# A change to a kernel

A Trainium2 kernel in raw Bass. Each change is traced through the code before it is run; then its result is given, and at the end why.

## The inputs

From the reference program:

~~~python
kernel_name = 'mk_seq_preln_d2_jaxref_r8_7bec94'
~~~

The reference program's inputs, by name, type and shape:

~~~text
L0_attn_hidden_states: float32 [2, 512, 256]
L0_attn_k_cache: float32 [2, 512, 16, 16]
L0_attn_v_cache: float32 [2, 512, 16, 16]
L0_attn_cos: float32 [2, 512, 16]
L0_attn_sin: float32 [2, 512, 16]
L0_attn_Wq: float32 [256, 256]
L0_attn_Wk: float32 [256, 256]
L0_attn_Wv: float32 [256, 256]
L0_attn_Wo: float32 [256, 256]
L0_attn_Wg: float32 [256, 256]
L0_attn_Wb: float32 [256, 16]
L0_attn_conv_wq: float32 [256, 4]
L0_attn_conv_wk: float32 [256, 4]
L0_attn_conv_wv: float32 [256, 4]
L0_attn_norm_w: float32 [16]
L0_ffn_gate_w: float32 [8, 256]
L0_ffn_expert_fc1: float32 [8, 176, 256]
L0_ffn_expert_fc2: float32 [8, 176, 256]
L0_ffn_expert_proj: float32 [8, 256, 176]
L0_ffn_shared_fc1: float32 [704, 256]
L0_ffn_shared_fc2: float32 [704, 256]
L0_ffn_shared_proj: float32 [256, 704]
L0_ffn_shared_gate_w: float32 [1, 256]
L1_attn_Wqkv: float32 [256, 2560]
L1_attn_Wo: float32 [2048, 256]
L1_ffn_gate_w: float32 [16, 256]
L1_ffn_w_gate: float32 [16, 176, 256]
L1_ffn_w_up: float32 [16, 176, 256]
L1_ffn_w_down: float32 [16, 256, 176]
~~~

## The kernel

This version passes the check below. Parts that the changes do not touch are left out, as marked.

~~~python
from contextlib import ExitStack
import numpy as np
import concourse.bass as bass
from concourse import mybir
P = 128
BATCH, SEQ, DIM = 2, 512, 256
TOK = BATCH * SEQ
NT = TOK // P
KD = DIM // P
HALF = TOK // 2
EPS = 1e-5
H0, D0, CONV = 16, 16, 4
# ... lines 13 to 41 left out
    def by(self, instruction, k=1):
        self.n += k
        return instruction.then_inc(self.sem, k)
def build(nc, io):
    ctx = ExitStack()
    with ctx:
# ... lines 48 to 51 left out
        bank = [ctx.enter_context(nc.psum_tensor(f"bank{i}", [P, 512], F32)) for i in range(8)]
# ... lines 53 to 85 left out
        class Norm:
# ... lines 87 to 107 left out
            def act_turn(self, act, half):
                for k in range(KD):
                    q = half * KD + k
                    act.wait_ge(ln_tp, q + 1)
                    nc.scalar.copy(xnT[:, k, half * HALF:(half + 1) * HALF], bank[q][:]).then_inc(ln_xT, 1)
# ... lines 113 to 120 left out
        norm = Norm()
        rest = make_rest(nc, io, sem, sb, arena, bank, dict(
            x_sb=x_sb, xn=xn, xnw=xnw, xnT=xnT, ident=ident, causal_t=causal_t, stats=stats, mv=mv, std=std, rstd=rstd,
            eps_ln=eps_ln, warm=warm, rw=rw, tri=tri, w0=w0, s_xres=s_xres, s_const=s_const, n_const=n_const,
            ln_st=ln_st, ln_mv=ln_mv, ln_rs=ln_rs, ln_std=ln_std, ln_xn=ln_xn, ln_tp=ln_tp, ln_xT=ln_xT))
        attn0 = make_attn0(nc, io, sem, sb, arena, bank, rest, dict(
            warm=warm, xnT=xnT, xn=xn, ident=ident, headmask=headmask, w0=w0, wo0=wo0, conv_w=conv_w, norm_w=norm_w,
            x_sb=x_sb, s_xres=s_xres, s_wk=s_wk, s_wr=s_wr, s_cst=s_cst, n_cst=32, s_id=s_id, s_const=s_const,
            n_const=n_const, ln_xT=ln_xT, ln_xn=ln_xn, norm=norm))
        block = ctx.enter_context(nc.Block())
        @block.sync
        def _(sp):
            for j in range(2):
                sp.dma_start(x_sb[:, 2 * j:2 * j + 2, :], io["x"][:, 2 * j:2 * j + 2, :]).then_inc(s_x[j].sem, 16)
            sp.dma_start(ident[:], io["ident"]).then_inc(s_id.sem, 16)
            for j in range(2, 4):
                sp.dma_start(x_sb[:, 2 * j:2 * j + 2, :], io["x"][:, 2 * j:2 * j + 2, :]).then_inc(s_x[j].sem, 16)
            sp.dma_start(w0[:, 0:2], io["w0"][:, 0:2]).then_inc(s_wk.sem, 16)
            sp.dma_start(headmask[:], io["headmask"]).then_inc(s_cst.sem, 16)
            sp.dma_start(conv_w[:], io["conv_w"]).then_inc(s_cst.sem, 16)
            sp.wait_ge(s_id.sem, 16)
            sp.dma_start(w0[:, 2:5], io["w0"][:, 2:5]).then_inc(s_wr.sem, 16)
            for dst, name in consts:
                sp.dma_start(dst[:], io[name]).then_inc(s_const.sem, 16)
            attn0.sp(sp)
            rest.sp(sp, attn0)
        @block.gpsimd
        def _(pool):
            pool.memset(eps_ln[:], EPS).then_inc(s_eps, 1)
            pool.memset(warm[:, 0:2], 0.0).then_inc(s_eps, 1)
            attn0.pool(pool)
            rest.pool(pool)
        @block.scalar
        def _(act):
            act.wait_ge(s_eps, 2)
            nc.scalar.activation(warm[:, 1:2], warm[:, 0:1], ACT.Sqrt)
            norm.act_std(act, 0)
            norm.act_turn(act, 0)
            norm.act_std(act, 1)
            attn0.act(act)
            rest.act(act, attn0)
        @block.tensor
        def _(pe):
            pe.wait_ge(s_id.sem, 16)
            norm.pe_turn(pe, 0)
            attn0.pe(pe)
            rest.pe(pe, attn0)
        @block.vector
        def _(dve):
            norm.dve(dve, s_x)
            attn0.dve(dve)
            rest.dve(dve, attn0)
def make_rest(nc, io, sem, sb, arena, bank, g):
    warm, spare = g["warm"], iter(range(2, 10))
    x_sb, xn, xnw, xnT, ident, causal_t, stats, mv, std, rstd, eps_ln, rw, tri, w0 = (
        g[n] for n in ("x_sb", "xn", "xnw", "xnT", "ident", "causal_t", "stats", "mv", "std", "rstd", "eps_ln", "rw", "tri", "w0"))
    s_xres, s_const, n_const = g["s_xres"], g["s_const"], g["n_const"]
    ln_st, ln_mv, ln_rs, ln_std, ln_xn, ln_tp, ln_xT = (
        g[n] for n in ("ln_st", "ln_mv", "ln_rs", "ln_std", "ln_xn", "ln_tp", "ln_xT"))
    def at(off, n):
        assert off + n <= ARENA
        return arena[:, off:off + n]
    sg = at(0, 1024).rearrange("p (r n) -> p r n", r=2)
    tt = at(1024, 1024).rearrange("p (r n) -> p r n", r=2)
    hh = at(2048, 1536).rearrange("p (r n) -> p r n", r=3)
    cb = at(4096, 1536).rearrange("p (r n) -> p r n", r=3)
    xnT2 = at(6144, KD * TOK).rearrange("p (k t) -> p k t", k=KD)
    NGRP, NH = BATCH * HKV, BATCH * HQ
    kT = at(10240, NGRP * SEQ).rearrange("p (g t) -> p g t", g=NGRP)
    v = at(12288, NGRP * KT * (DH + 1)).rearrange("p (g k d) -> p g k d", g=NGRP, k=KT)
    th, pr = at(14352, P_ALL), at(15632, P_ALL)
    qr, rt, ru, on, oT = (at(16912 + SEQ * i, SEQ) for i in range(5))
    cosT, sinT = at(20000, SEQ), at(20512, SEQ)
    wkv = at(21024, HKV * 2 * KD * DH).rearrange("p (g y k d) -> p g y k d", g=HKV, y=2, k=KD)
    wq = at(22048, 2 * KD * P).rearrange("p (r k n) -> p r k n", r=2, k=KD)
    wo = at(22560, 2 * DIM).rearrange("p (r n) -> p r n", r=2)
    NW = 5
    w_gu = at(35204, NW * 2 * KD * P).rearrange("p (r n) -> p r n", r=NW)
    w_dn = at(35204 + NW * 512, NW * DIM).rearrange("p (r n) -> p r n", r=NW)
    cwT = w0[:].rearrange("p t k n -> p (t k n)")[:, 0:1024].rearrange("p (r n) -> p r n", r=2)
# ... lines 201 to 212 stand in the diff
    sidx = sb("sidx", [P, 2, 2, 4], mybir.dt.int32)
    ridx = sb("ridx", [P, NB], mybir.dt.int32)
    row_a, row_b, c_lane, c_exp = sb("row_a", [P, NB]), sb("row_b", [P, NB]), sb("c_lane", [P, NB]), sb("c_exp", [P, 8])
    tab = sb("tab", [P, 2, NB], mybir.dt.int32)
    rows_in = nc.dram_tensor("rows_in", ((MOE[0][0] * CAP // P + 1) * P, DIM + 2), F32, kind="Internal").ap()
    rows_out = nc.dram_tensor("rows_out", ((NB + 2 * NT) * P, DIM), F32, kind="Internal").ap()
    class Dispatch:
        def __init__(self, base):
            E, names = MOE[0][0], {}
            for name, n in (("mk", 64), ("mks", 16), ("pos", 64), ("gp", 64), ("tk", 64), ("sf", 8), ("gf", 16), ("wk", 16),
                            ("nb", E), ("cb", E), ("ce", E), ("dl", E), ("over", E * E), ("prod", E * E),
                            ("ge", NB * E), ("ej", NB), ("cs", NB), ("row", NB)):
                names[name] = at(base, n)
                base += n
            v4 = lambda a: a.rearrange("p (r t e) -> p r t e", r=2, e=E)
            self.mk, self.pos, self.gp, self.tk = (v4(names[n]) for n in ("mk", "pos", "gp", "tk"))
            self.mks = names["mks"].rearrange("p (r e) -> p r e", r=2)
            self.sf = names["sf"].rearrange("p (k t) -> p k t", k=2)
            self.gf = names["gf"].rearrange("p (r k t) -> p r k t", r=2, k=2)
            self.wk = names["wk"].rearrange("p (r k t) -> p r k t", r=2, k=2)
            self.nb, self.cb, self.ce, self.dl = (names[n] for n in ("nb", "cb", "ce", "dl"))
            self.over, self.prod = (names[n].rearrange("p (i j) -> p i j", i=E) for n in ("over", "prod"))
            self.ge = names["ge"].rearrange("p (b e) -> p b e", e=E)
            self.ej, self.cs, self.row = (names[n] for n in ("ej", "cs", "row"))
    dp = Dispatch(4736)
    class Scratch:
        def __init__(self, s, base):
            E, NE = MOE[s][0], MOE_GATES[s]
            sizes = [4 * E, 4 * E, 12, 4 * NE, 4 * E * E, 4 * E * E]
            offs = [base + sum(sizes[:i]) for i in range(len(sizes))]
            lg, ex, sm, cw, gt, eq = (at(o, n) for o, n in zip(offs, sizes))
            v3 = lambda a, n: a.rearrange("p (t e) -> p t e", e=n)
            self.lg, self.ex, self.cw, self.sm = v3(lg, E), v3(ex, E), v3(cw, NE), sm.rearrange("p (a t) -> p a t", a=3)
            self.gt, self.eq = (a.rearrange("p (t i j) -> p t i j", t=4, i=E) for a in (gt, eq))
            self.gtf, self.eqf = gt, eq
    scr = [Scratch(0, 5472), Scratch(0, 4096), Scratch(1, 24000)]
    scr.append(scr[2])
    IT, LAST = [], []
    T0 = MOE_TILES[0] - SHARED
    AHEAD = 1
    for s in range(2):
        T = (T0, MOE_TILES[1])[s]
        for half in range(2):
            L0 = len(LAST)
            LAST += [0] * T
            whole = T if half == 0 else (AHEAD, T - 3)[s]
            its = [(i, 0, 512) for i in range(whole)] + [(i, c0, 256) for c0 in (0, 256) for i in range(whole, T)]
            for i, c0, n in its:
                LAST[L0 + i] = len(IT)
                IT.append((s, half, i, c0, n, L0 + i))
    F0H1, F0B, F0END = T0, T0 + AHEAD, 2 * T0 + T0 - AHEAD
    F1 = F0END
    F1H1, F1S, F1END = F1 + 22, F1 + 41, F1 + 47
    NL0 = 2 * T0
    assert len(IT) == F1END and IT[F0H1][1] == 1 and IT[F1][0] == 1 and IT[F1H1][1] == 1 and IT[F1S][4] == 256
    slot_of = lambda M: IT[M][5] % NW
    loads_of = lambda M: 32 * (IT[M][5] // NW + 1)
    def cuts_of(s, i):
        E, _, F, _ = MOE[s]
        cuts = sorted({0, P} | {c - i * P for c in range(F, E * F + 1, F) if 0 < c - i * P < P})
        return [(a, b, min((i * P + a) // F, MOE_GATES[s] - 1)) for a, b in zip(cuts, cuts[1:])]
    pieces = {M: cuts_of(1, IT[M][2]) for M in range(F1, F1END)}
    NBL = [16 * ((NB - j + 2) // 3) for j in range(3)]
    cb_n = {M: NBL[M % 3] + 16 * sum(len(pieces[m]) for m in range(M, F1 - 1, -3)) for M in range(F1, F1END)}
    LEAD = 3
    PAIRS = [5, 0, 4, 1]
    def ring(M):
        if M < F0B:
            return (bank[4], bank[5]) if M % 2 == 0 else (bank[0], bank[1])
        if M < F1:
            both = bank[PAIRS[(M - F0B) % 4]]
            return both[:, 0:256], both[:, 256:512]
        return (bank[2], bank[3]) if (M - F1) % 2 == 0 else (bank[4], bank[5])
    Y = [[(bank[2], bank[3]), (bank[6], bank[7])], [(bank[0], bank[1]), (bank[6], bank[7])]]
    b_x, b_gu, b_h, b_yb = bank[2], (bank[0], bank[4]), bank[3], bank[1]
    LN = [(t, 4 + t) for t in range(4)] + 2 * [(0, 1), (2, 3), (4, 5), (6, 7)]
    LN_RES = [1, 2, 3, 4, 5, 6, 7, 8, 10, 10, 12, 12]
    LN_OLD = [0, 0, 0, 0, 2, 4, 2, 4, 5, 6, 7, 8]
    LN_BANK = [bank[7], bank[7], bank[6], bank[6], bank[2], bank[3], bank[2], bank[2], bank[2], bank[2], bank[6], bank[7]]
    RT = [(0, 2, bank[6]), (0, 4, bank[6]), (1, 10, bank[2]), (1, 12, bank[6])]
# ... lines 293 to 322 left out
    s_ro = [sem(f"bl_ro{j}") for j in range(3)]
    s_ld, s_ix = [sem(f"ds_ld{e}") for e in range(2)], sem("bl_ix")
    s_bx, s_bxe, s_bg, s_bsi, s_bm, s_bt, s_bte, s_bd, s_bye = (
        sem(f"bl_{n}") for n in ("x", "xe", "g", "si", "m", "t", "te", "d", "ye"))
    cw_dram = nc.dram_tensor("cw_rows", (4, 16, HALF), F32, kind="Internal").ap()
    class Rest:
# ... lines 329 to 357 left out
        def ln_evac(self, act, e):
# ... lines 359 to 366 left out
            nc.scalar.copy(dst, src).then_inc(ln_xT, 1)
# ... lines 368 to 434 left out
        def cw_evac(self, act, r):
            s, _, bk = RT[r]
            act.wait_ge(s_ct, r - 1)
            nc.scalar.copy(cwT[0:MOE_GATES[s], r % 2, :], bk[0:MOE_GATES[s], :]).then_inc(s_cwT, 1)
# ... lines 439 to 475 left out
            for b in range(2):
                step(dve, nc.vector.tensor_reduce(xnw[:, 4 * b + 2 * r:4 * b + 2 * r + 2, DIM + 1], dp.gp[:, r, 2 * b:2 * b + 2, :],
                                                  AX.X, ALU.add))
            nc.vector.tensor_copy(sidx[:, r, :, :], dp.sf).then_inc(s_pl, 1)
            for k in range(2):
                ins = nc.vector.scalar_tensor_tensor(out=dp.tk[:, k, :, :], in0=c.lg[:], scalar=float(k), in1=c.ex[:],
                                                     op0=ALU.is_equal, op1=ALU.mult)
                s_r.by(ins)
            dve.wait_ge(s_r.sem, s_r.n)
            step(dve, nc.vector.tensor_reduce(dp.wk[:, r, :, :], dp.tk, AX.X, ALU.add))
        def block_table(self, dve):
            E, step = MOE[0][0], self.step
            bc = lambda a: a.unsqueeze(1).to_broadcast([P, E, E])
            step(dve, nc.vector.tensor_tensor(dp.over, bank[7][:, 64:64 + E].unsqueeze(2).to_broadcast([P, E, E]), bc(c_edge[:]),
                                              ALU.is_gt))
            step(dve, nc.vector.tensor_reduce(dp.nb, dp.over, AX.X, ALU.add))
            step(dve, nc.vector.tensor_tensor(dp.prod, tri[0][:].rearrange("p (i j) -> p i j", i=E), bc(dp.nb), ALU.mult))
            step(dve, nc.vector.tensor_reduce(dp.cb, dp.prod, AX.X, ALU.add))
            step(dve, nc.vector.tensor_tensor(dp.ce, dp.cb, dp.nb, ALU.add))
            row = c_row[:].unsqueeze(2).to_broadcast([P, NB, E])
            step(dve, nc.vector.tensor_tensor(dp.ge, row, dp.ce.unsqueeze(1).to_broadcast([P, NB, E]), ALU.is_ge))
            step(dve, nc.vector.tensor_reduce(dp.ej, dp.ge, AX.X, ALU.add))
            step(dve, nc.vector.tensor_tensor(dp.ge, dp.ge, dp.nb.unsqueeze(1).to_broadcast([P, NB, E]), ALU.mult))
            step(dve, nc.vector.tensor_reduce(dp.cs, dp.ge, AX.X, ALU.add))
            step(dve, nc.vector.scalar_tensor_tensor(out=dp.row, in0=dp.ej, scalar=float(CAP // P), in1=dp.cs,
                                                     op0=ALU.mult, op1=ALU.subtract))
            step(dve, nc.vector.tensor_tensor(dp.row, dp.row, c_row[:], ALU.add))
            nc.vector.tensor_scalar(tab[:, 0, :], dp.row, float(E * CAP // P), float(P), ALU.min, ALU.mult).then_inc(s_tab, 1)
            nc.vector.tensor_scalar(tab[:, 1, :], dp.ej, float(E - 1), float(WE), ALU.min, ALU.mult).then_inc(s_tab, 1)
        def block_turn(self, pe, j):
            pe.wait_ge(s_cb[j % 3], 16 * (j // 3 + 1))
            if j == 0:
                pe.wait_ge(s_sy, 1)
            else:
                pe.wait_ge(s_bxe, j)
            for k in range(KD):
                mm = nc.tensor.transpose(b_x[:, k * P:(k + 1) * P], xg[:, j % 3, k * P:(k + 1) * P], ident[:])
            mm.then_inc(s_bx, 1)
        def block_gate_up(self, pe, j, off):
            pe.wait_ge(s_bxe, j + 1)
            if j == 0:
                pe.wait_ge(s_we, n_we)
                pe.wait_ge(s_silu, F0B - 1)
            elif j == 1:
                pe.wait_ge(s_silu, F0B)
            else:
                pe.wait_ge(s_bm, j - 1)
            w = w_all[:, bass.ds(off, 2 * KD * FE)].rearrange("p (y k n) -> p k y n", y=2, k=KD)
            for k in range(KD):
                mm = nc.tensor.matmul(b_gu[j % 2][:, 0:2 * FE].rearrange("p (y n) -> p y n", y=2), xgT[:, j % 2, k, :], w[:, k, :, :],
                                      start=(k == 0), stop=(k == KD - 1))
            mm.then_inc(s_bg, 1)
        def block_hidden(self, pe, j):
            pe.wait_ge(s_bm, j + 1)
            if j == 0:
                pe.wait_ge(s_sy, 1)
            else:
                pe.wait_ge(s_bte, j)
            for q in range(2):
                mm = nc.tensor.transpose(b_h[0:HB, q * P:(q + 1) * P], bh[:, j % 2, q * HB:(q + 1) * HB], ident[:])
            mm.then_inc(s_bt, 1)
        def block_down(self, pe, j, off):
            pe.wait_ge(s_bte, j + 1)
            if j == 0:
                pe.wait_ge(s_h, F0B - 1)
            else:
                pe.wait_ge(s_bye, j)
            w = w_all[0:HB, 2 * KD * FE:][:, bass.ds(off, 2 * DIM)].rearrange("p (q n) -> p q n", q=2)
            for q in range(2):
                mm = nc.tensor.matmul(b_yb[:, 0:DIM], bhT[0:HB, j % 2, q, :], w[:, q, :], start=(q == 0), stop=(q == 1))
            mm.then_inc(s_bd, 1)
        def block_x(self, act, j):
            act.wait_ge(s_bx, j + 1)
            if j >= 2:
                act.wait_ge(s_bg, j - 1)
            nc.scalar.copy(xgT[:, j % 2, :, :], b_x[:, 0:DIM].rearrange("p (k n) -> p k n", k=KD)).then_inc(s_bxe, 1)
        def block_silu(self, act, j):
            act.wait_ge(s_bg, j + 1)
            if j >= 2:
                act.wait_ge(s_bm, j - 1)
# ... lines 556 to 564 stand in the diff
            if j >= 2:
                dve.wait_ge(s_bt, j - 1)
            nc.vector.tensor_tensor(bh[:, j % 2, :], bs[:, j % 2, :], b_gu[j % 2][:, FE:2 * FE], ALU.mult).then_inc(s_bm, 1)
        def block_h(self, dve, j):
            dve.wait_ge(s_bt, j + 1)
            if j >= 2:
                dve.wait_ge(s_bd, j - 1)
            nc.vector.tensor_copy(bhT[0:HB, j % 2, :, :], b_h[0:HB, 0:2 * P].rearrange("p (q n) -> p q n", q=2)).then_inc(s_bte, 1)
        def add_shared(self, dve, half, b):
            for l in (0, 1) if b == 0 else (2, 3):
                n = b * 4 + 2 * half + l % 2
                ins = nc.vector.scalar_tensor_tensor(out=x_sb[:, n, :], in0=Y[0][half][l // 2][:, (l % 2) * DIM:(l % 2 + 1) * DIM],
                                                     scalar=scr[half].cw[:, l, 8:9], in1=x_sb[:, n, :], op0=ALU.mult, op1=ALU.add)
            ins.then_inc(s_sy, 1)
        def add_rows(self, dve, q):
            dve.wait_ge(s_ld[q // 2], 32)
            dve.wait_ge(s_sy, 4 if q == 3 else 3 if q == 1 else 2)
            for k in range(2):
                for n in (2 * q, 2 * q + 1):
                    b, half, u = n // 4, n // 2 % 2, n % 2
                    src = (xn, xg1)[k]
                    ins = nc.vector.scalar_tensor_tensor(out=x_sb[:, n, :], in0=src[:, n, :],
                                                         scalar=dp.wk[:, half, k, 2 * b + u:2 * b + u + 1], in1=x_sb[:, n, :],
                                                         op0=ALU.mult, op1=ALU.add)
                    if k == 0:
                        s_cx.by(ins)
                if k == 0:
                    dve.wait_ge(s_cx.sem, s_cx.n)
            s_xres.by(ins)
        def load_gu(self, sp, L):
            s = 0 if L < NL0 else 1
            i = SHARED + L % T0 if s == 0 else (L - NL0) % MOE_TILES[1]
            if L >= NW:
                sp.wait_ge(s_pu, LAST[L - NW] + 1)
            sp.dma_start(w_gu[:, L % NW, :], io[f"w_gu{s}"][i]).then_inc(s_wt[L % NW], 16)
        def load_dn(self, sp, L):
            s = 0 if L < NL0 else 1
            i = SHARED + L % T0 if s == 0 else (L - NL0) % MOE_TILES[1]
            if L >= NW:
                sp.wait_ge(s_pd, LAST[L - NW] + 1)
            sp.dma_start(w_dn[:, L % NW, :], io[f"w_dn{s}"][i]).then_inc(s_wt[L % NW], 16)
        def load_cb(self, sp, M):
            s, half, i, c0, n, L = IT[M]
            if i == 0:
                sp.wait_ge(s_cwd, 16 * (half + 1))
            sp.wait_ge(s_h, M - 2)
            for a, b, e in pieces[M]:
                src = cw_dram[2 * s + half, e:e + 1, c0:c0 + n].to_broadcast([b - a, n])
                sp.dma_start(cb[a:b, M % 3, 0:n], src).then_inc(s_cb[M % 3], 16)
        def store_cw(self, sp, r):
            NE = MOE_GATES[RT[r][0]]
            sp.wait_ge(s_cwT, r - 1)
            sp.dma_start(cw_dram[r, 0:NE, :], cwT[0:NE, r % 2, :]).then_inc(s_cwd, 16)
        def sp(self, sp, attn0):
            sp.wait_ge(attn0.s_ft, 8)
            for L in range(NW):
                self.load_gu(sp, L)
                self.load_dn(sp, L)
            sp.wait_ge(attn0.s_sz, 3)
            flat = rows_in.rearrange("(p a) d -> p (a d)", p=P)
            zeros = attn0.zeros[:, 0:129].unsqueeze(1).to_broadcast([P, 26, 129])
            for q in range(5):
                sp.dma_start(flat[:, 26 * 129 * q:26 * 129 * (q + 1)].rearrange("p (a d) -> p a d", a=26), zeros).then_inc(s_zf, 16)
            sp.wait_ge(attn0.s_xyd, 16)
            sp.wait_ge(attn0.s_xy, 16)
            for i in range(SHARED):
                for a, b, e in cuts_of(0, i):
                    o = e * WE + i * P + a - e * FE
                    dst = w_all[:, e * WE:e * WE + 2 * KD * FE].rearrange("p (q n) -> p q n", n=FE)
                    sp.dma_start(dst[:, :, i * P + a - e * FE:i * P + b - e * FE],
                                 io["w_gu0"][i].rearrange("p (q n) -> p q n", n=P)[:, :, a:b]).then_inc(s_we, 16)
            back = io["w_dn0"].rearrange("i p d -> (i p) d")
            for e in range(MOE[0][0]):
                dst = w_all[0:HB, e * WE + 2 * KD * FE:(e + 1) * WE].rearrange("p (q d) -> p q d", q=2)
                sp.dma_start(dst, back[e * FE:(e + 1) * FE, :].rearrange("(q p) d -> p q d", p=HB)).then_inc(s_we, 16)
            sp.dma_start(cosT, io["cosT"]).then_inc(s_cs, 16)
            sp.dma_start(sinT, io["sinT"]).then_inc(s_cs, 16)
            sp.dma_start(wkv, io["wkv"]).then_inc(s_cs, 16)
            for h in range(2):
                sp.dma_start(wq[:, h], io["wq1"][h]).then_inc(s_wq[h], 16)
# ... lines 645 to 650 left out
            for j in range(NB):
# ... lines 652 to 655 left out
                sp.dma_start(xg[:, j % 3, :], rows_in[bass.ds(row, P), :]).then_inc(s_cb[j % 3], 16)
                if j == 2:
                    for L in range(F0B, F0B + NW - 1):
                        self.load_gu(sp, L)
                        self.load_dn(sp, L)
                if j == 5:
                    for L in range(F0B + NW - 1, NL0):
                        self.load_gu(sp, L)
                        self.load_dn(sp, L)
            for j in range(3):
                sp.wait_ge(s_ro[j], NBL[j])
            back = rows_out[NB * P:, :].rearrange("(k n p) d -> k p n d", k=2, p=P)
            for q in range(2):
                for k in range(2):
                    sp.dma_start((xn, xg1)[k][:, 4 * q:4 * q + 4, :], back[k][:, 4 * q:4 * q + 4, :]).then_inc(s_ld[q], 16)
            for n in range(NH):
                if n < NH - 2:
                    sp.wait_ge(s_q, n + 1)
                    sp.dma_start(wq[:, n % 2], io["wq1"][(n + 2) % HQ]).then_inc(s_wq[n % 2], 16)
                if 1 <= n < NH - 1:
                    sp.wait_ge(s_y, n)
                    sp.dma_start(wo[:, (n + 1) % 2], io["wo1"][(n + 1) % HQ]).then_inc(s_wo[(n + 1) % 2], 16)
                if n == 29:
                    self.store_cw(sp, 2)
                if 2 <= n < 2 + NW:
                    self.load_gu(sp, NL0 + n - 2)
                    self.load_dn(sp, NL0 + n - 2)
            for M in range(F1, F1END):
                L = M - F1 + NL0
                if M >= F1 + NW - 1 and L + 1 < len(LAST):
                    self.load_gu(sp, L + 1)
                if M >= F1 + NW and L < len(LAST):
                    self.load_dn(sp, L)
                if M == F1 + 18:
                    self.store_cw(sp, 3)
                self.load_cb(sp, M)
                if M == F1H1 + 4:
                    sp.wait_ge(s_xres.sem, 14)
                    sp.dma_start(io["out"][:, 0:4, :], x_sb[:, 0:4, :]).then_inc(s_out, 16)
            for q in range(2):
                sp.wait_ge(s_xres.sem, 15 + q)
                sp.dma_start(io["out"][:, 4 + 2 * q:6 + 2 * q, :], x_sb[:, 4 + 2 * q:6 + 2 * q, :]).then_inc(s_out, 16)
            sp.wait_ge(s_out, 48)
        def pool(self, pool):
            pool.wait_ge(s_const.sem, n_const)
            pool.memset(ones[:], 1.0).then_inc(s_one, 1)
            nc.gpsimd.iota(c_base[:], [[CAP, 8]], base=-1, channel_multiplier=0,
                           allow_small_or_imprecise_dtypes=True).then_inc(s_one, 1)
            nc.gpsimd.iota(c_edge[:], [[P, 8]], base=0, channel_multiplier=0,
                           allow_small_or_imprecise_dtypes=True).then_inc(s_one, 1)
            nc.gpsimd.iota(c_row[:], [[1, NB]], base=0, channel_multiplier=0,
                           allow_small_or_imprecise_dtypes=True).then_inc(s_one, 1)
            nc.gpsimd.iota(c_lane[:], [[P, NB]], base=0, channel_multiplier=1,
                           allow_small_or_imprecise_dtypes=True).then_inc(s_one, 1)
            nc.gpsimd.iota(xnw[:, :, DIM], [[P, NT]], base=NB * P, channel_multiplier=1,
                           allow_small_or_imprecise_dtypes=True).then_inc(s_one, 1)
            nc.gpsimd.iota(c_exp[:], [[1, 8]], base=1, channel_multiplier=0,
                           allow_small_or_imprecise_dtypes=True).then_inc(s_one, 1)
            pool.wait_ge(s_one, 7)
            pool.wait_ge(s_zf, ZF)
            for r in range(2):
                pool.wait_ge(s_pl, SX[r])
                pool.wait_ge(ln_xn, NT + 4 * r + 4)
                for l in range(4):
                    for k in range(2):
                        nc.gpsimd.indirect_dma_start(rows_in, bass.IndirectOffsetOnAxis(ap=sidx[:, r, k, l:l + 1], axis=0),
                                                     xnw[:, l // 2 * 4 + 2 * r + l % 2, :], None).then_inc(s_rows, 16)
            pool.wait_ge(s_tab, 2)
            for j in range(NB + 2):
                if j < NB:
                    pool.wait_ge(s_cb[j % 3], 16 * (j // 3 + 1))
                    nc.gpsimd.tensor_scalar(row_a[:, j:j + 1], xg[:, j % 3, DIM:DIM + 1], c_lane[:, j:j + 1], 0.0,
                                            ALU.max, ALU.add).then_inc(s_ix, 1)
                    nc.gpsimd.tensor_scalar(row_b[:, j:j + 1], xg[:, j % 3, DIM + 1:DIM + 2], dp.ej[:, j:j + 1], 1.0,
                                            ALU.subtract, ALU.is_equal).then_inc(s_ix, 1)
                    pool.wait_ge(s_ix, 4 * j + 2)
                    nc.gpsimd.tensor_scalar(row_b[:, j:j + 1], row_b[:, j:j + 1], float(NT * P), row_a[:, j:j + 1],
                                            ALU.mult, ALU.add).then_inc(s_ix, 1)
                    pool.wait_ge(s_ix, 4 * j + 3)
                    nc.gpsimd.tensor_copy(ridx[:, j:j + 1], row_b[:, j:j + 1]).then_inc(s_ix, 1)
                if j >= 2:
# ... lines 737 to 744 stand in the diff
                for o, gap in ((0, 512), (P_OFF[3], P)):
                    blocks = pr[:, o:o + 2 * gap].rearrange("p (a n) -> p a n", a=2)[:, :, 0:P]
                    nc.gpsimd.tensor_tensor(blocks, blocks, causal_t[:].unsqueeze(1).to_broadcast([P, 2, P]),
                                            ALU.mult).then_inc(s_p, 1)
        def done(self, eng, M):
            if M < F1:
                eng.wait_ge(s_h, M + 1)
            else:
                eng.wait_ge(s_mu, M - F1 + 1)
        def gate(self, pe, M, attn0):
            s, half, i, c0, n, L = IT[M]
            cols = slice(half * HALF + c0, half * HALF + c0 + n)
            pe.wait_ge(s_wt[slot_of(M)], loads_of(M))
            if i == 0:
                pe.wait_ge(ln_xT, 4 + (2, 4, 10, 12)[2 * s + half])
            if M == 1:
                pe.wait_ge(attn0.s_oe[0], 16)
            elif M == F1:
                pe.wait_ge(s_rot, rots(f"q{NH - 1}"))
                pe.wait_ge(s_cwT, 1)
            elif M == F1 + 1:
                pe.wait_ge(s_th, 3 * NH - 1)
            elif M == F0B:
                self.done(pe, F0B - 1)
            elif M == F0B + 1:
                pe.wait_ge(s_bm, NB - 1)
            elif M == F0B + 2:
                pe.wait_ge(s_bm, NB)
            elif M == F0B + 3:
                pe.wait_ge(s_bye, NB)
            elif F0B < M < F1:
                self.done(pe, M - 4)
            elif M:
                pe.wait_ge(s_silu, M - 1)
            for k in range(KD):
                mm = nc.tensor.matmul(ring(M)[0][:, 0:n], w_gu[:, slot_of(M), k * P:(k + 1) * P], xnT[:, k, cols],
                                      start=(k == 0), stop=(k == KD - 1))
            mm.then_inc(s_pg, 1)
        def up(self, pe, M, attn0):
            s, half, i, c0, n, L = IT[M]
            cols = slice(half * HALF + c0, half * HALF + c0 + n)
            if M == F1:
                pe.wait_ge(s_th, 3 * NH - 2)
            elif M == F1 + 1:
                pe.wait_ge(s_th, 3 * NH)
            elif M >= 2 and not F0B <= M < F1:
                self.done(pe, M - 2)
            for k in range(KD):
                mm = nc.tensor.matmul(ring(M)[1][:, 0:n], w_gu[:, slot_of(M), (KD + k) * P:(KD + k + 1) * P], xnT[:, k, cols],
                                      start=(k == 0), stop=(k == KD - 1))
            mm.then_inc(s_pu, 1)
        def gate_up(self, pe, M, attn0):
            self.gate(pe, M, attn0)
            self.up(pe, M, attn0)
        def down(self, pe, M, attn0):
            s, half, i, c0, n, L = IT[M]
            pe.wait_ge(s_h, M + 1)
            if M == 0:
                pe.wait_ge(attn0.s_oe[1], 16)
            elif M == F0H1:
                pe.wait_ge(s_tab, 2)
                pe.wait_ge(s_pl, PS[1])
                pe.wait_ge(ln_xT, 4 + 4)
            elif M == F1:
                pe.wait_ge(s_oT, 2 * NH)
            elif M == F1H1:
                pe.wait_ge(s_cwT, 2)
                pe.wait_ge(ln_xT, 4 + 12)
            for j in range(n // P):
                l = c0 // P + j
                mm = nc.tensor.matmul(Y[s][half][l // 2][:, (l % 2) * DIM:(l % 2 + 1) * DIM],
                                      hh[:, M % 3, j * P:(j + 1) * P], w_dn[:, slot_of(M), :],
                                      start=(i == 0 and l % 2 == 0), stop=True, skip_group_check=True)
            mm.then_inc(s_pd, 1)
        def keys(self, pe, grp, dst):
            b, kv = grp // HKV, grp % HKV
            for k in range(KD):
                mm = nc.tensor.matmul(dst[:], wkv[:, kv, 0, k, :], xnT2[:, k, b * SEQ:(b + 1) * SEQ],
                                      start=(k == 0), stop=(k == KD - 1))
            mm.then_inc(s_k, 1)
# ... lines 825 to 1017 left out
        def v_evac(self, act, grp, src):
            act.wait_ge(s_v, grp + 1)
            nc.scalar.copy(v[:, grp, :, 0:DH], src[:].rearrange("p (k d) -> p k d", k=KT)).then_inc(s_ve, 1)
# ... lines 1021 to 1275 left out
def make_attn0(nc, io, sem, sb, arena, bank, rest, g):
# ... lines 1277 to 1280 left out
    def at(off, n):
        assert off + n <= ARENA
        return arena[:, off:off + n]
# ... lines 1284 to 1436 left out
    class Attn0:
# ... lines 1438 to 1701 left out
        def act(self, act):
# ... lines 1703 to 1758 left out
            nc.scalar.copy(wul[:], bank[3][:, 0:P]).then_inc(s_wul, 1)
            silu_v(1)
            for i in range(8):
                j0, g2 = i // 2 * 4, i % 2
                act.wait_ge(s_ua, i + 1)
                nc.scalar.copy(pul[:, j0:j0 + 4, 4 * g2:4 * g2 + 4, :].rearrange("p j c i -> p j (c i)"),
                               bank[4 + i % 4][:].rearrange("p (j x y) -> p j x y", j=4, y=2)[:, :, :, 0]).then_inc(s_uz, 1)
                if g2:
# ... lines 1767 to 1769 left out
                    for j in range(j0, j0 + 4):
                        ins = nc.scalar.copy(ful[1][:, j:CH, :, j].rearrange("p r c -> p c r"), pul[:, j, :, j:CH])
                    ins.then_inc(s_uz, 1)
            for i in range(4):
                act.wait_ge(s_vt, i + 1)
                nc.scalar.copy(rt[:, 2 * i:2 * i + 2, :, D0:32].rearrange("p n h d -> p (n h) d"),
                               bank[i][:].rearrange("p (m d) -> p m d", d=D0)).then_inc(s_siv, 1)
            for u in range(8):
                act.wait_ge(s_kqm, u + 1)
                nc.scalar.copy(kq[:, u, :], bank[6 + u % 2][:]).then_inc(s_kqe, 1)
# ... lines 1780 to 1788 left out
            def ft_out(i):
                y, r0, n = i % 2, i // 2 * 4, 2 if i == 7 else 4
                act.wait_ge(s_ft, i + 1)
                nc.scalar.copy(ftc[:, :, y, r0:r0 + n].rearrange("p u r -> p r u"),
                               b_ft[i % 3][:, 0:n * P].rearrange("p (r u) -> p r u", r=n)).then_inc(s_fta, 1)
            for a in range(KD):
                for u in range(2):
                    ins = nc.scalar.copy(qc[:, a, :].rearrange("p (n v u x) -> p n v u x", n=NT, v=2, u=2)[:, :, :, u, :],
# ... lines 1797 to 1824 left out
            def xye(i):
# ... lines 1826 to 1831 left out
                nc.scalar.copy(xy_x(i), xy_from(i, 0)).then_inc(s_xya, 1)
# ... lines 1833 to 1838 left out
            for c in range(NCH):
                t, c8, par, u, s = c // 8, c % 8, c % 2, c // 4, c // 2 % 2
                if c < NCH - 1:
                    for h in range(2):
# ... lines 1843 to 1852 left out
                        else:
                            ins = nc.scalar.copy(dst, src)
# ... lines 1855 to 1857 left out
                if par:
                    for h in range(2):
# ... lines 1860 to 1862 left out
                        for b in range(BATCH):
                            o = b * 64 + (1 - s) * 32
                            pr = c8 // 2
                            ins = nc.scalar.copy(
# ... lines 1867 to 1886 left out
        def act_turn(self, act, t):
            act.wait_ge(s_ftt, t + 1)
            nc.scalar.copy(fyt, b_fin[:]).then_inc(s_fte, 1)
# ... lines 1890 to 2271 left out
~~~

## The check

Each version is built for the chip and then run in the instruction-level simulator with its race detector on. The run must end, and the outputs must be finite and agree with the reference within bounds. A version can fail by a data race, a semaphore race, a deadlock, NaN or inf, wrong values, a read of memory that it has not written, or a refusal by the build. The simulator fills memory that was never written with NaN and refuses most reads of bytes that still belong to an earlier tile.

## Change 1, to the kernel above

~~~diff
--- before.py
+++ after.py
@@ -201,12 +201,12 @@
     rc = sb("rc", [P, KT])
     FE, HB = MOE[0][2], MOE[0][2] // 2
     w_all = at(23296, MOE[0][0] * WE)
-    xg = at(17664, 3 * (DIM + 2)).rearrange("p (r n) -> p r n", r=3)
+    xg = at(18432, 3 * (DIM + 2)).rearrange("p (r n) -> p r n", r=3)
     xgT = at(15120, 512).rearrange("p (r k n) -> p r k n", r=2, k=KD)
     bs = at(15632, 2 * FE).rearrange("p (r n) -> p r n", r=2)
     bh = at(15632 + 2 * FE, 2 * FE).rearrange("p (r n) -> p r n", r=2)
     bhT = at(16384, 512).rearrange("p (r j n) -> p r j n", r=2, j=2)
-    yo = at(16896, 768).rearrange("p (r n) -> p r n", r=3)
+    yo = at(16896, 1536).rearrange("p (r n) -> p r n", r=6)
     xg1 = at(26624, NT * DIM).rearrange("p (n d) -> p n d", n=NT)
     ones = sb("ones", [P, P])
     c_base, c_edge, c_row = sb("c_base", [P, 8]), sb("c_edge", [P, 8]), sb("c_row", [P, NB])
@@ -556,9 +556,9 @@
             nc.scalar.activation(bs[:, j % 2, :], b_gu[j % 2][:, 0:FE], ACT.Silu).then_inc(s_bsi, 1)
         def block_y(self, act, j):
             act.wait_ge(s_bd, j + 1)
-            if j >= 3:
-                act.wait_ge(s_ro[j % 3], 16 * (j // 3))
-            nc.scalar.copy(yo[:, j % 3, :], b_yb[:, 0:DIM]).then_inc(s_bye, 1)
+            if j >= 6:
+                act.wait_ge(s_ro[j % 3], 16 * (j // 3 - 1))
+            nc.scalar.copy(yo[:, j % 6, :], b_yb[:, 0:DIM]).then_inc(s_bye, 1)
         def block_mul(self, dve, j):
             dve.wait_ge(s_bsi, j + 1)
             dve.wait_ge(s_bg, j + 1)
@@ -737,8 +737,10 @@
                     i = j - 2
                     pool.wait_ge(s_ix, 4 * i + 4)
                     pool.wait_ge(s_bye, i + 1)
+                    if i >= 3:
+                        pool.wait_ge(s_ro[i % 3], 16 * (i // 3))
                     nc.gpsimd.indirect_dma_start(rows_out, bass.IndirectOffsetOnAxis(ap=ridx[:, i:i + 1], axis=0),
-                                                 yo[:, i % 3, :], None).then_inc(s_ro[i % 3], 16)
+                                                 yo[:, i % 6, :], None).then_inc(s_ro[i % 3], 16)
             pool.memset(v[:, :, :, DH:DH + 1], 1.0).then_inc(s_one, 1)
             for n in range(NH):
                 pool.wait_ge(s_ex, n + 1)
~~~

### Trace

1. Inventory of the diff.
 - Hunk 1: `xg` moves in the arena from column 17664 to 18432, with its shape unchanged at 3 x 258. `yo` stays at 16896 and grows from 3 slots of 256 columns to 6.
 - Hunk 2: `block_y` (scalar engine) writes slot `j % 6`. Its `s_ro` wait starts at j = 6 with value `16 * (j // 3 - 1)`.
 - Hunk 3: the pool loop gains a wait on `s_ro[i % 3]` of `16 * (i // 3)` for i >= 3. The scatter now reads `yo[:, i % 6, :]`.

2. Layout. `yo` covers 16896 to 16896 + 1536 = 18432. `xg` covers 18432 to 18432 + 774 = 19206. Below `yo`, `bhT` covers 16384 to 16896. Above `xg`, `cosT` begins at 20000. `xgT` is 15120 to 15632, and `bs` and `bh` lie between 15632 and 16384, given that `bhT` was placed behind them. None of the block-phase buffers touch. The arena does not grow, since `w_dn` already reaches past 35204.

3. Aliases with layer-1 attention buffers. `qr, rt, ru, on, oT` start at 16912, 17424, 17936, 18448 and 18960, each 512 long. The old `yo` shared with `qr` and `rt`, and the old `xg` with `rt` and `ru`. The new `yo` shares with `qr`, `rt` and `ru` (to 18432). The new `xg` shares with `ru` (18432 to 18448), `on` and the first 246 columns of `oT`. Question: can attention write these while block data is live?

4. The writers of `qr` to `oT` are left out, but their inputs are visible. The layer-1 path needs `x_sb` after `add_rows`, which begins `dve.wait_ge(s_ld[q // 2], 32)`. The sync engine issues those loads only after `sp.wait_ge(s_ro[j], NBL[j])` for all three j. `NBL[j] = 16 * ((NB - j + 2) // 3)` counts every scatter of class j. So rotations and attention outputs that depend on the new residual follow the full completion of every scatter.

5. Does that chain also cover `xg`? Its readers are the PE transposes in `block_turn` and the pool's `row_a` and `row_b` operations. The pool waits `s_ix` at `4 * i + 4` before scatter i, so its reads of block i are complete. The scatter also waits `s_bye` at i + 1, which follows `s_bd`, `s_bte`, `s_bt`, `s_bm`, `s_bg`, `s_bxe` and `s_bx` for that block. Both readers lie before `s_ro`, so a later write of `on` or `oT` is ordered after them.

6. Is anything from attn0 still alive at 18432 to 19206 when `xg` is first loaded? attn0's arena map is left out. The first `xg` load reads `rows_in`, and the index operations producing those rows come from routing on the normalised post-attention residual. The printed zero fill is finished before the pool scatter through `pool.wait_ge(s_zf, ZF)`. The exact `s_rows` wait of the sync engine stands in lines left out. Among the printed early loads, `cosT`, `sinT`, `wkv` and `wq` start at 20000 or above, and `w_all` at 23296. `xnT2`, `kT` and `v` end at 14352. No printed live buffer covers the new columns.

7. Slot reuse of `yo`, by hand. For j = 0 to 5 the slots are 0 to 5, each first use, without a wait.
 - j = 6: slot 0, wait `s_ro[0] >= 16 * (2 - 1) = 16`, which is scatter 0.
 - j = 7: `s_ro[1] >= 16`, scatter 1. j = 8: `s_ro[2] >= 16`, scatter 2.
 - j = 9: slot 3, `s_ro[0] >= 32`, scatters 0 and 3; scatter 3 last read slot 3.
 - j = 14: slot 2, `s_ro[2] >= 48`, scatters 2, 5 and 8; scatter 8 read slot 2.
 - For the end, the zero fill gives 5 * 26 * 129 = 16770 = 65 * 258 columns, so E * CAP / P = 64. NB is not printed; with 23 blocks, j = 22 uses slot 4 and waits `s_ro[1] >= 96`, the six scatters 1, 4, 7, 10, 13 and 16. Scatter 16 read slot 4.
 In general the count up to j - 6 in the class is j // 3 - 1, so the arithmetic agrees for any NB.

8. Can two scatters fill one semaphore together? The Trainium skill's DMA page warns that two DMAs in flight sharing a semaphore let a multiple-of-16 wait pass early. With the scalar wait relaxed, `yo` no longer keeps scatter i behind scatter i - 3. The new line does: for i = 3 it waits `s_ro[0] >= 16`; i = 5, `s_ro[2] >= 16`; i = 6, `s_ro[0] >= 32`; i = 22, `s_ro[1] >= 112` (seven earlier in class 1). Each class has one scatter in flight, so every 16 in the count belongs to a definite scatter. The scalar wait for 32 at j = 9 can be met only by scatter 3, because scatter 6 is issued after 32 is reached. The question closes at `pool.wait_ge(s_ro[i % 3], 16 * (i // 3))`.

9. Write order in `rows_out`. At most three scatters overlap, as the old wait also allowed. Padding targets come from `c_lane`, value j * 128 + p, distinct per block; real rows go to the token rows selected by k. Different scatters therefore name different rows.

10. Did the removed early scalar wait protect something else? For j = 3 it implied scatter 0 done and hence `s_ix >= 4`. The reload of `xg[:, j % 3]` needs readers of block j - 3, and its waits are left out. `block_y(j)` comes after load j, and `block_y(j - 1)` implied only scatter j - 4. So that wait could not have ordered the reload of block j against block j - 3. PSUM `b_yb` is guarded separately: `block_down` waits `s_bye` at j, and `block_y` waits `s_bd` at j + 1.

11. Deadlock. The pool at loop trip j = 5 first computes index 5, then waits for scatter 0, 1, 2 or their successors: for i = 3, scatter 0, issued on trip 2. The awaited DMA was always issued earlier on the pool's own queue and needs no later instruction. The scalar wait for scatter j - 6 needs `s_bye` at j - 5, signalled earlier on the scalar engine, and index j - 6. Pool trip j - 4 does issue index j - 4 first, which needs only `xg` block j - 4, already consumed before block j's down product. No cycle appears.

12. Legality and writing. `yo` slots are written at full 256 columns by a scalar copy out of PSUM into SBUF before the scatter, guarded by `pool.wait_ge(s_bye, i + 1)`. The slot matches on both sides (`j % 6` and `i % 6`). `xg` loads are 258 wide and fill a slot. The pool touches only SBUF.

13. Weighing. No printed line yields a fault. The riskiest access is the scatter from six slots on three semaphores, closed by the pool's wait before each issue. The remaining doubt is an unseen use of columns 18432 to 19206 by attn0 or an early initialisation of `on` or `oT`. The forecast is a pass.

Verdict before the run: it passes the check (chance of passing: 86 in 100).

### Result

The version passed the check. It also gave the right result on a Trainium2 chip.

## Why change 1 passed

A near version failed with a semaphore race:

~~~text
SemaphoreRace: Activation (I-2359) waits for semaphore $171 bl_ro0 >= 16, which can be met by Pool (I-1282) (incremented it to 16) and also by Pool (I-1318) (incremented it to 32): on hardware the wait may pass after either.
~~~

From that version to this one:

~~~diff
--- before.py
+++ after.py
@@ -738,4 +738,6 @@
                     pool.wait_ge(s_ix, 4 * i + 4)
                     pool.wait_ge(s_bye, i + 1)
+                    if i >= 3:
+                        pool.wait_ge(s_ro[i % 3], 16 * (i // 3))
                     nc.gpsimd.indirect_dma_start(rows_out, bass.IndirectOffsetOnAxis(ap=ridx[:, i:i + 1], axis=0),
                                                  yo[:, i % 6, :], None).then_inc(s_ro[i % 3], 16)
~~~

With six `yo` slots, `block_y` no longer waits at j = 3, 4 or 5. That old wait did two jobs: it protected the slot, and, because `pool.wait_ge(s_bye, i + 1)` precedes each scatter, it kept scatter i behind scatter i - 3 on the same `s_ro`. The added `pool.wait_ge(s_ro[i % 3], 16 * (i // 3))` takes over the second job.

The near version lacks only that line. Its message names Activation waiting for `bl_ro0 >= 16`, which in the printed code is `block_y` at j = 6. The two Pool instructions are likely scatters 0 and 3, since the message does not give their block numbers. Both could be in flight, so 16 did not prove that scatter 0 had finished reading slot 0. In the passing version scatter 3 is issued only after `s_ro[0]` reaches 16, so that 16 belongs to scatter 0 alone, and 32 at j = 9 to scatters 0 and 3.

The deciding rule is in the message, and the Trainium skill's DMA page gives the hardware reason: a DMA's 16 arrives as separate engine completions, and two DMAs sharing a semaphore can fill the count together. The passing version was right on the chip; the near version on a chip is not run.

The trace in hindsight. The forecast was right. Step 8 decided it: it asked whether two scatters could fill one semaphore together and closed the question at the pool's wait, the line whose absence fails in the near version. Recounting the layout, the slot trips (j = 6, 9, 14, 22) and the wait values 16, 32, 48, 96 and 112 gives the same figures.

Steps 4, 6 and 10 rested partly on left-out lines: the writers of `qr` to `oT`, attn0's arena map, the `s_rows` wait and the `xg` reload waits. Step 7's 23 blocks was an assumption, stated as such. The pass shows no conflict there that the simulator detects, and the chip run gave the right result.

To carry over. When a buffer gets more slots and its reuse wait is relaxed, check whether that wait also kept two DMAs on one semaphore from being in flight together. If it did, then as long as the two DMAs still share one semaphore, the later DMA's increment must still be ordered after the earlier one's, or after every wait for an intermediate count that leaves it out.
